# Transformer layer with causal self-attention, cross-attention and routed feed-forward

A Trainium2 kernel in raw Bass, and a series of changes to it. Each change is traced through the code, then its result is given.

The kernel projects the inputs, runs causal self-attention, and then runs the output projection, cross-attention and routed feed-forward row chunk by row chunk, with most matmul operands held as high and low float16 parts. Self-attention handles eight groups of four heads, two groups a lap for four laps, and every engine walks the same numbered steps; a closing stage of a 512-query chunk runs a fixed lag after the chunk's last unit. The tensor engine makes scores and row-maximum tiles in rings of three PSUM slots, the scalar engine exponentiates into a ring of five `probs` tiles, and Pool adds some tiles into `total`. Denominators travel by DMA through `den`, `inv_small`, `inv_rows` and `inv`, after which Pool scales the output. Counting semaphores, with thresholds computed from the lap and the item number, order the engines and the transfers.

## The inputs

The reference program's inputs, by name, type and shape:

~~~text
x: float32 [2, 2048, 512]
ctx_1024: float32 [2, 77, 512]
mask_Bx1x1xS2_ff0: float32 [2, 1, 1, 77]
L0_attn_Wqkv: float32 [1536, 512]
L0_attn_Wout: float32 [512, 512]
L0_attn_bout: float32 [512]
L0_xattn_Wq: float32 [512, 512]
L0_xattn_bq: float32 [512]
L0_xattn_Wk: float32 [512, 512]
L0_xattn_bk: float32 [512]
L0_xattn_Wv: float32 [512, 512]
L0_xattn_bv: float32 [512]
L0_xattn_Wo: float32 [512, 512]
L0_xattn_bo: float32 [512]
L0_ffn_w1: float32 [8, 512, 256]
L0_ffn_b1: float32 [8, 256]
L0_ffn_w2: float32 [8, 256, 512]
L0_ffn_b2: float32 [8, 512]
L0_ffn_centroids: float32 [8, 512]
L0_ffn_w_route: float32 [8, 512]
~~~

## The kernel

This version passes the check below. Parts that the changes do not touch are left out, as marked.

~~~python
from contextlib import ExitStack
import concourse.bass as bass
from concourse import mybir
F32, F16, BF16 = mybir.dt.float32, mybir.dt.float16, mybir.dt.bfloat16
ALU, ACT, AX = mybir.AluOpType, mybir.ActivationFunctionType, mybir.AxisListType
B, T, D, H, DH = 2, 2048, 512, 16, 32
S2 = 77
E, DE = 8, 256
N = B * T
P = 128
KT = D // P
HG = P // DH
NG = H // HG
CH = 512
NC = N // CH
CPB = T // CH
TT = CH // P
FT = E * DE // P
EPS = 1e-5
NEG = -1e9
XS = 32.0
WS = 512.0
UN = 1.0 / (XS * WS)
QK = XS * XS
MASKED = -1e30
TERMS = ((0, 0), (1, 0), (0, 1))
class Count:
    def __init__(self, nc, stack, name, per):
        self.sem, self.per = stack.enter_context(nc.semaphore(name)), per
    def lead(self, engine, made=0):
        engine.sem_inc(self.sem, self.per - made)
    def at(self, lap, k):
        return (lap + 1) * self.per + k + 1
def sems(nc, stack, name, n):
    return [stack.enter_context(nc.semaphore(f"{name}{s}")) for s in range(n)]
def start_stored(sp, *rings):
    for ring in rings:
        for s in ring:
            sp.sem_inc(s, 1)
def stored_at(n):
    return 16 * n + 1
def project(nc, S, xT, wqkvT, ctxT, wk, wv, woutT, wq, wo, w1, w2, centroids, routeT, smalls, bk, bv,
            q_parts, k_parts, v_rows, w_parts, k_blocks, v_ctx):
    OT = 2 * KT
    PER = OT + TT
    NB, NQ, NV, NU = 8, 4, 2, 2
    RAWS = 2
    KVC = B * S2
# ... lines 49 to 55 left out
    NP = len(pieces)
    KEEP = sum(dst is not None for _, dst, _ in pieces)
    SLOTS = [(u, o) for u in range(NC - 1) for o in (2, 6)]
    PIECE_AT = {SLOTS[n]: n for n in range(NP)}
    CTX, CENT = 4, 5
    ITEMS = []
# ... lines 62 to 67 left out
    NUMBER = {item: n for n, item in enumerate(ITEMS)}
    def taken(n):
        who = "act" if ITEMS[n][0] == "key" else "dve"
        return who, sum(("act" if kind == "key" else "dve") == who for kind, _, _ in ITEMS[:n + 1])
    with ExitStack() as stack:
        sb = lambda *a: stack.enter_context(nc.sbuf_tensor(*a))
        sem = lambda name: stack.enter_context(nc.semaphore(name))
# ... lines 75 to 91 left out
        prod = stack.enter_context(nc.psum_tensor("prod", [P, NB, CH], F32))
# ... lines 93 to 107 left out
        def piece_parts(n):
            dst = pieces[n][1]
            return dst if dst is not None else [cut[:, n % RAWS, s] for s in range(2)]
        @block.sync
        def _(sp):
            def load_x(u):
                if u >= NU:
                    sp.wait_ge(x_lo_ready, u - NU + 1)
                sp.dma_start(x_raw[:, u % NU], xT[:, u * CH:(u + 1) * CH].rearrange(
                    "(t p) n -> p t n", p=P)).then_inc(x_loaded[u % NU], 16)
# ... lines 118 to 123 left out
            def store_piece(n):
                if pieces[n][2] is not None:
                    sp.wait_ge(piece_lo, n + 1)
                    sp.dma_start(w_parts[pieces[n][2]], cut[:, n % RAWS]).then_inc(cut_stored[n % RAWS], 16)
# ... lines 128 to 177 left out
            for a in range(RAWS):
                sp.wait_ge(cut_stored[a], 16 * sum(p[2] is not None and n % RAWS == a for n, p in enumerate(pieces)))
            sp.wait_ge(kv_stored, 32)
            sp.wait_ge(small_loaded, 16 * len(smalls))
        @block.gpsimd
        def _(pool):
            nc.gpsimd.memset(S["ident"][:], 0.0).then_inc(consts, 1)
            nc.gpsimd.memset(S["power"][:], -0.5).then_inc(consts, 1)
            nc.gpsimd.memset(blocks[:], 0.0).then_inc(cleared, 1)
            pool.wait_ge(consts, 2)
            nc.gpsimd.affine_select(out=S["ident"][:], in_=S["ident"][:], compare_op=ALU.not_equal, fill=1.0, base=0,
                                    pattern=[[-1, P]], channel_multiplier=1).then_inc(consts, 1)
            pool.wait_ge(squared, 2)
            nc.gpsimd.tensor_tensor(cent_rn[:], cent_ss[:], S["power"][0:E, 0:1], ALU.pow).then_inc(norm_ready, 1)
        @block.scalar
        def _(act):
            def weights(n):
                act.wait_ge(w_loaded[n], 16)
                cols = slice(n * D, (n + 1) * D)
                nc.scalar.activation(w_hi[:, :, cols], w_raw[:, :, cols], ACT.Copy, scale=WS).then_inc(w_hi_ready, 1)
            def split_x(u):
                act.wait_ge(x_loaded[u % NU], 16 * (u // NU + 1))
                if u >= NU:
                    act.wait_ge(prod_ready, NUMBER["v", u - NU, PER - 1] + 1)
                nc.scalar.activation(x_hi[:, u % NU], x_raw[:, u % NU], ACT.Copy, scale=XS).then_inc(x_hi_ready, 1)
# ... lines 203 to 241 left out
        def _(dve):
            def weights(n):
                dve.wait_ge(w_hi_ready, n + 1)
                cols = slice(n * D, (n + 1) * D)
                nc.vector.scalar_tensor_tensor(w_lo[:, :, cols], w_raw[:, :, cols], WS, w_hi[:, :, cols],
                                               ALU.mult, ALU.subtract).then_inc(w_lo_ready, 1)
            def split_x(u):
                dve.wait_ge(x_hi_ready, u + 1)
                nc.vector.scalar_tensor_tensor(x_lo[:, u % NU], x_raw[:, u % NU], XS, x_hi[:, u % NU],
                                               ALU.mult, ALU.subtract).then_inc(x_lo_ready, 1)
            def split_piece(n):
                dve.wait_ge(piece_hi, n + 1)
                hi, lo = piece_parts(n)
                nc.vector.scalar_tensor_tensor(lo, raw[:, n % RAWS], WS, hi, ALU.mult,
                                               ALU.subtract).then_inc(piece_lo, 1)
# ... lines 257 to 260 left out
            for u in range(NC):
# ... lines 262 to 276 left out
                if u == 1:
                    dve.wait_ge(squared, 1)
                    nc.vector.tensor_scalar(cent_ss[:], cent_ss[:], 1e-24, None, ALU.max).then_inc(squared, 1)
                if u == 2:
                    dve.wait_ge(norm_ready, 1)
                    nc.vector.tensor_scalar(cent[:], cent[:], cent_rn[:], None, ALU.mult).then_inc(cent_ready, 1)
                if u == CTX:
                    dve.wait_ge(ctx_loaded, 48)
                    for b in range(B):
                        n = NUMBER["val", u, b]
                        dve.wait_ge(prod_ready, n + 1)
                        nc.vector.tensor_tensor(vals_made[:, b], prod[0:S2, n % NB], bv_bc[:],
                                                ALU.add).then_inc(dve_took, 1)
                if u == CENT:
                    n = NUMBER["cent", u, 0]
# ... lines 292 to 303 left out
            def product(n):
                if n >= NB:
                    who, count = taken(n - NB)
                    pe.wait_ge(act_took if who == "act" else dve_took, count)
                return prod[:, n % NB]
# ... lines 309 to 346 left out
def self_attention(nc, S, x_rows, q_parts, k_parts, v_rows, o_parts, inv_rows):
    NR = 3 * DH
    NM = NR + 2
    GROUPS = B * NG
    LAPS = GROUPS // 2
    KU = [(c, kt) for c in range(CPB) for kt in range((c + 1) * TT)]
    VU = [(c, kt, h) for c, kt in KU for h in range(HG)]
    AUX = []
    LATER = 4
    for c in range(CPB):
        items = [("max", c, (j, h, s)) for j in range(TT) for h in range(HG) for s in range(c + 1)]
        AUX += items[:LATER] + [("rows", c - 1, None)] * (c > 0) + items[LATER:]
    AUX.append(("rows", CPB - 1, None))
    LAST_MAX = [max(n for n, x in enumerate(AUX) if x[:2] == ("max", c)) for c in range(CPB)]
    NKU, NVU, NAUX = len(KU), len(VU), len(AUX)
    POOLED = [[n for n, (k, kt) in enumerate(KU) if k == c and (kt >= c * TT or kt % 3 != 2)]
              for c in range(CPB)]
    ADDS = [n for tiles in POOLED for n in tiles[1:]]
    NP = 5
    RING = 3
    VALUES, SUMS = 4, 6
    TOTALS = 8
    TAKEN = VALUES + 1, TOTALS + 1
    DEN_MOVED = TAKEN[1] + 1
    INVERTED = DEN_MOVED + 6
    INV_STORED = INVERTED + 1
    INV_LOADED = INV_STORED + 4
    SCALED = INV_LOADED + 4
    UPPER = SCALED + 6
    LOWER = UPPER + 2
    STORED = LOWER + 1
    TAIL = STORED + 1
    REFILLED = [TAIL + 20 * c for c in range(CPB)]
    READY = 6
    SCALE = DH ** -0.5 / QK
    LAST_TILE = [max(n for n, k in enumerate(KU) if k[0] == c) for c in range(CPB)]
    CHUNK_OF = {t: c for c, t in enumerate(LAST_TILE)}
    def schedule():
        off = lambda c, kt: max(kt - c * TT, 0) * P
        steps = [0.06 + 0.6 * (CH - off(c, kt)) / CH for c, kt, _ in VU]
        busy = [0.0] * NVU
        for t in LAST_TILE:
            busy[(t * HG + HG - 1 + INVERTED) % NVU] += 0.2
        cost = []
        for what, c, unit in AUX:
            if what == "rows":
                cost.append(1.0 if c < CPB - 1 else 2.0)
            else:
                j, _, s = unit
                cost.append(0.06 + 0.53 * (1.0 if s < c else (j + 1) / TT))
        rate = (sum(cost) + sum(busy)) / sum(steps)
        ends = [sum(cost[:n + 1]) for n in range(NAUX)]
        spent = [sum(rate * a - b for a, b in zip(steps[:u], busy[:u])) for u in range(NVU + 1)]
        def done(u, lead):
            t = spent[u % NVU] + lead + (u // NVU) * ends[-1]
            laps, rest = divmod(t, ends[-1])
            return int(laps) * NAUX + sum(e <= rest + 1e-9 for e in ends)
# ... lines 404 to 415 left out
    DONE = schedule()
    def done_by(p):
        return DONE[p % NVU] + p // NVU * NAUX
    def before(n, ring, per):
        k = n % per
        return n - ring if k >= ring else n - k - 1 - (per - 1 - k) % ring
    def adds_upto(k):
        return k // NKU * len(ADDS) + sum(
            max(sum(n <= k % NKU for n in tiles[1:]), tiles[0] <= k % NKU) for tiles in POOLED if tiles)
    def laps(engine, step):
        for s in range(TAIL):
            step(0, s, 0, None)
        with engine.Fori(0, LAPS - 1) as i:
            for s in range(TAIL, TAIL + 2 * NVU):
                step(i, s, None, None)
        for s in range(TAIL, TAIL + 2 * NVU):
            step(LAPS - 1, s, None, 2 * NVU)
    def unit_at(s, lag, first, end):
        p = s - lag
        return None if (first is not None and p < first) or (end is not None and p >= end) else p
    def tile_at(s, lag, first, end):
        p = unit_at(s, lag, first, end)
        return p // HG if p is not None and p % HG == HG - 1 else None
    def chunk_at(s, lag, first, end):
        k = tile_at(s, lag, first, end)
        return k // NKU * CPB + CHUNK_OF[k % NKU] if k is not None and k % NKU in CHUNK_OF else None
    AHEAD = AUX.index(("rows", 0, None)) + 10
    def aux_at(s, first, end):
        if first is not None:
            reached = [AHEAD + (done_by(TAIL) - AHEAD) * n // TAIL for n in (s, s + 1)]
        else:
            reached = done_by(s), done_by(s + 1)
        return [n for n in range(*reached) if end is None or n < 2 * NAUX]
    with ExitStack() as stack:
        sb = lambda *a: stack.enter_context(nc.sbuf_tensor(*a))
        ps = lambda *a: stack.enter_context(nc.psum_tensor(*a))
        q_pair = [sb(f"q_pair{a}", [NM, CPB, HG, CH], F16) for a in range(2)]
        k_pair = [sb(f"k_pair{a}", [NM, HG, T], F16) for a in range(2)]
        v_sb = [sb(f"v_sb{a}", [P, T // P, P], F32) for a in range(2)]
        probs = sb("probs", [P, NP, HG, CH], F32)
        total = sb("total", [P, 2, HG, CH], F32)
        ones = sb("ones", [P, DH], F32)
        ident_f = sb("ident_f", [P, P], F32)
        ident = sb("ident_bf", [P, P], BF16)
        future_f = sb("future_f", [P, 2, P], F32)
        future = sb("future", [P, 2, P], BF16)
        seg_max = sb("seg_max", [P, 2, HG, TT, CPB], F32)
        row_max = sb("row_max", [P, HG, TT], F32)
        max_rows = sb("max_rows", [HG * TT, 2, 2, P], F16)
        o_raw = sb("o_raw", [P, 2, CH], F32)
        den = sb("den", [P, 2, CH], F32)
        inv_small = sb("inv_small", [P, 2, CH // DH], F32)
        inv = sb("inv", [P, 2, CH], F32)
# ... lines 469 to 474 left out
        made, const_ready, factors_ready = (stack.enter_context(nc.semaphore(s)) for s in
                                            ("made", "const_ready", "factors_ready"))
        qk_loaded = [sems(nc, stack, f"qk_loaded{a}_", CPB) for a in range(2)]
        v_loaded = sems(nc, stack, "v_loaded", 2)
        o_stored = sems(nc, stack, "o_stored", 2)
        rows_moved = sems(nc, stack, "rows_moved", 2)
        den_moved, inv_stored, inv_loaded = (stack.enter_context(nc.semaphore(s)) for s in
                                             ("den_moved", "inv_stored", "inv_loaded"))
        st_ready = Count(nc, stack, "st_ready", 2 * NVU)
        exp_done = Count(nc, stack, "exp_done", 2 * NVU)
        pv_done = Count(nc, stack, "pv_done", 2 * NKU)
        den_ready = Count(nc, stack, "den_ready", 2 * CPB)
        o_taken = Count(nc, stack, "o_taken", 2 * CPB)
        den_taken = Count(nc, stack, "den_taken", 2 * CPB)
# ... lines 489 to 497 left out
        block = stack.enter_context(nc.Block())
        @block.gpsimd
        def _(pool):
            nc.gpsimd.memset(ones[:], 1.0).then_inc(made, 1)
            nc.gpsimd.memset(ident_f[:], 0.0).then_inc(made, 1)
            nc.gpsimd.memset(future_f[:], 0.0).then_inc(made, 1)
            pool.wait_ge(made, 3)
            nc.gpsimd.affine_select(out=ident_f[:], in_=ident_f[:], compare_op=ALU.not_equal, fill=1.0, base=0,
                                    pattern=[[-1, P]], channel_multiplier=1).then_inc(made, 1)
            for n, sign in enumerate((1, -1)):
                nc.gpsimd.affine_select(out=future_f[:, n], in_=future_f[:, n], compare_op=ALU.is_ge, fill=MASKED,
                                        base=0, pattern=[[-sign, P]], channel_multiplier=sign).then_inc(made, 1)
            pool.wait_ge(made, 6)
            nc.gpsimd.tensor_copy(ident[:], ident_f[:]).then_inc(const_ready, 1)
            nc.gpsimd.tensor_copy(future[:], future_f[:]).then_inc(const_ready, 1)
            pool.wait_ge(const_ready, 2)
            nc.gpsimd.memset(k_pair[0][NR:NM], QK).then_inc(factors_ready, 1)
            pool.wait_ge(factors_ready, 1)
            nc.gpsimd.memset(k_pair[1][NR:NM], QK).then_inc(factors_ready, 1)
            pool.wait_ge(factors_ready, 2)
            added.lead(pool)
            scaled.lead(pool)
            split_done.lead(pool)
            def step(i, s, first, end):
                k = tile_at(s, 1, first, end)
                if k is not None and k % NKU in ADDS:
                    c, n = KU[k % NKU][0], adds_upto(k) - 1
                    starts = k % NKU == POOLED[c][1]
                    pool.wait_ge(exp_done.sem, exp_done.at(i, HG * k + HG - 1))
                    off = max(KU[k % NKU][1] - c * TT, 0) * P
                    summed = total[:, c % 2]
                    if starts:
                        pool.wait_ge(den_ready.sem, den_ready.at(i, k // NKU * CPB + c - 2))
                        other = probs[:, (k // NKU * NKU + POOLED[c][0]) % NP]
                    else:
                        pool.wait_ge(added.sem, added.at(i, n - 1))
                        other = summed
                    last = nc.gpsimd.tensor_tensor(summed[:, :, off:], other[:, :, off:], probs[:, k % NP, :, off:],
                                                   ALU.add)
                    if starts and off:
                        last = nc.gpsimd.tensor_copy(summed[:, :, 0:off], other[:, :, 0:off])
                    last.then_inc(added.sem, 1)
                c = chunk_at(s, SCALED, first, end)
                if c is not None:
                    pool.wait_ge(inv_loaded, 16 * (2 * CPB * i + c + 1))
                    pool.wait_ge(split_done.sem, split_done.at(i, c - 1))
                    nc.gpsimd.tensor_tensor(o_sb[:], o_raw[:, c % 2], inv[:, c % 2],
                                            ALU.mult).then_inc(scaled.sem, 1)
                c = chunk_at(s, LOWER, first, end)
                if c is not None:
                    pool.wait_ge(o_hi_done.sem, o_hi_done.at(i, c))
                    nc.gpsimd.tensor_tensor(o_out[:, c % 2, 1], o_sb[:], o_out[:, c % 2, 0],
                                            ALU.subtract).then_inc(split_done.sem, 1)
            laps(pool, step)
        @block.sync
        def _(sp):
            def load(g, a, c):
                b, f = g // NG, (g % NG) * P
                cols = bass.ds(b * T + c * CH, CH)
                for rows, parts, order in ((k_pair[a][:, :, c * CH:(c + 1) * CH], k_parts, (0, 0, 1)),
                                           (q_pair[a][:, c], q_parts, (0, 1, 0))):
                    for r, part in enumerate(order):
                        sp.dma_start(rows[r * DH:(r + 1) * DH],
                                     parts[part, bass.ds(f, P), cols].rearrange("(h p) n -> p h n", p=DH)).then_inc(
                                         qk_loaded[a][c], 16)
                if c == 0:
                    sp.dma_start(v_sb[a][:], v_rows[bass.ds(b * T, T), bass.ds(f, P)].rearrange(
                        "(t p) f -> p t f", p=P)).then_inc(v_loaded[a], 16)
            def turn(i, n):
                c = n // NAUX * CPB + AUX[n % NAUX][1]
                sp.wait_ge(s_read.sem, s_read.at(i, n))
                for part in range(2):
                    sp.dma_start(q_pair[c // CPB % 2][NR + part:NR + part + 1, c % CPB].rearrange("a h n -> a (h n)"),
                                 max_rows[:, c % 2, part]).then_inc(rows_moved[c % 2], 16)
            def step(i, s, first, end):
                for n in aux_at(s, first, end):
                    if AUX[n % NAUX][0] == "rows":
                        turn(i, n)
                if end is not None and s == TAIL:
                    for a in range(2):
                        sp.wait_ge(o_stored[a], stored_at(CPB * (LAPS - 1)))
                    load_rows(sp, S, x_rows, o_parts, 0)
                for c in range(CPB):
                    k = tile_at(s, REFILLED[c], first, end)
                    if k is not None and k % NKU == NKU - 1 and (end is None or k < 0):
                        sp.wait_ge(pv_done.sem, pv_done.at(i, k))
                        load(2 * i + k // NKU + 2, k // NKU % 2, c)
                c = chunk_at(s, DEN_MOVED, first, end)
                if c is not None:
                    sp.wait_ge(den_taken.sem, den_taken.at(i, c))
                    sp.dma_start(inv_small[:, c % 2], den[0:P:DH, c % 2]).then_inc(den_moved, 16)
                c = chunk_at(s, INV_STORED, first, end)
                if c is not None:
                    sp.wait_ge(recips.sem, recips.at(i, c))
                    sp.dma_start(inv_rows[c % 2].rearrange("h (a b) -> (h a) b", b=CH // DH),
                                 inv_small[:, c % 2]).then_inc(inv_stored, 16)
                c = chunk_at(s, INV_LOADED, first, end)
                if c is not None:
                    sp.wait_ge(inv_stored, 16 * (2 * CPB * i + c + 1))
                    sp.dma_start(inv[:, c % 2], inv_rows[c % 2].rearrange("h (a n) -> h a n", a=1).broadcast_to(
                        [HG, DH, CH])).then_inc(inv_loaded, 16)
                c = chunk_at(s, STORED, first, end)
                if c is not None:
                    sp.wait_ge(split_done.sem, split_done.at(i, c))
                    g = 2 * i + c // CPB
                    b, f = g // NG, (g % NG) * P
                    sp.dma_start(o_parts[:, bass.ds(f, P), bass.ds(b * T + c % CPB * CH, CH)].rearrange(
                        "s p n -> p s n"), o_out[:, c % 2]).then_inc(o_stored[c % 2], 16)
# ... lines 606 to 619 left out
        def _(act):
# ... lines 621 to 625 left out
            def upper(i, n):
                k = n // NAUX * CPB + AUX[n % NAUX][1]
                slot = n % (2 * NAUX) % RING
                act.wait_ge(s_ready.sem, s_ready.at(i, n))
                act.wait_ge(rows_moved[k % 2], stored_at(2 * (CPB * i + k // 2)))
                nc.scalar.activation(max_rows[:, k % 2, 0], s_ps[0:HG * TT, slot, 0:P], ACT.Copy,
                                     scale=-1.0 / QK).then_inc(upper_ready.sem, 1)
            def step(i, s, first, end):
                for n in aux_at(s, first, end):
                    if AUX[n % NAUX][0] == "rows":
                        upper(i, n)
                p = unit_at(s, 0, first, end)
                if p is not None:
                    c, kt, h = VU[p % NVU]
                    off = max(kt - c * TT, 0) * P
                    k = p // HG
                    act.wait_ge(st_ready.sem, st_ready.at(i, p))
                    if h == 0:
                        act.wait_ge(pv_done.sem, pv_done.at(i, k - NP))
                        act.wait_ge(added.sem, added.at(i, adds_upto(k - NP) - 1))
                    nc.scalar.activation(probs[:, k % NP, h, off:], st_ps[:, p % (2 * NVU) % RING, off:], ACT.Exp,
                                         scale=SCALE).then_inc(exp_done.sem, 1)
                c = chunk_at(s, TAKEN[0], first, end)
                if c is not None:
                    act.wait_ge(pv_done.sem, pv_done.at(i, c // CPB * NKU + LAST_TILE[c % CPB]))
                    act.wait_ge(scaled.sem, scaled.at(i, c - 2))
                    nc.scalar.activation(o_raw[:, c % 2], o_ps[:], ACT.Copy).then_inc(o_taken.sem, 1)
                c = chunk_at(s, TAKEN[1], first, end)
                if c is not None:
                    act.wait_ge(den_ready.sem, den_ready.at(i, c))
                    nc.scalar.activation(den[:, c % 2], den_ps[:], ACT.Copy, scale=1.0 / XS).then_inc(den_taken.sem, 1)
                c = chunk_at(s, UPPER, first, end)
                if c is not None:
                    act.wait_ge(scaled.sem, scaled.at(i, c))
                    act.wait_ge(o_stored[c % 2], stored_at(CPB * i + c // 2))
                    nc.scalar.activation(o_out[:, c % 2, 0], o_sb[:], ACT.Copy).then_inc(o_hi_done.sem, 1)
            for n in range(AHEAD):
                if AUX[n][0] == "rows":
# ... lines 664 to 666 left out
        def _(dve):
            for count in (s_read, max_ready, recips):
                count.lead(dve)
            def aux(i, n):
                what, c, unit = AUX[n % NAUX]
                slot = n % (2 * NAUX) % RING
                k = n // NAUX * CPB + c
                dve.wait_ge(s_ready.sem, s_ready.at(i, n))
                if what == "rows":
                    dve.wait_ge(upper_ready.sem, upper_ready.at(i, k))
                    nc.vector.scalar_tensor_tensor(max_rows[:, k % 2, 1], s_ps[0:HG * TT, slot, 0:P], -1.0 / QK,
                                                   max_rows[:, k % 2, 0], ALU.mult,
                                                   ALU.subtract).then_inc(s_read.sem, 1)
                    return
                j, h, s = unit
                width = CH if s < c else (j + 1) * P
                nc.vector.reduce_max(seg_max[:, k % 2, h, j, s:s + 1], s_ps[:, slot, 0:width], AX.X).then_inc(s_read.sem, 1)
                if n % NAUX == LAST_MAX[c]:
                    dve.wait_ge(s_read.sem, s_read.at(i, n))
                    nc.vector.reduce_max(row_max[:], seg_max[:, k % 2, :, :, 0:c + 1], AX.X).then_inc(max_ready.sem, 1)
            def step(i, s, first, end):
                for n in aux_at(s, first, end):
                    aux(i, n)
                c = chunk_at(s, INVERTED, first, end)
                if c is not None:
                    dve.wait_ge(den_moved, 16 * (2 * CPB * i + c + 1))
                    nc.vector.reciprocal(inv_small[:, c % 2], inv_small[:, c % 2]).then_inc(recips.sem, 1)
            for n in range(AHEAD):
                aux(0, n)
            laps(dve, step)
        @block.tensor
        def _(pe):
            for count in (st_ready, pv_done, den_ready, s_ready):
                count.lead(pe)
            def aux(i, n):
                what, c, unit = AUX[n % NAUX]
                k = n // NAUX * CPB + c
                slot, a = n % (2 * NAUX) % RING, k // CPB % 2
                pe.wait_ge(s_read.sem, s_read.at(i, before(n, RING, 2 * NAUX)))
                if what == "rows":
                    pe.wait_ge(max_ready.sem, max_ready.at(i, k))
                    nc.tensor.transpose(s_ps[0:HG * TT, slot, 0:P], row_max[:].rearrange("p h j -> p (h j)"),
                                        ident_f[:]).then_inc(s_ready.sem, 1)
                    return
                j, h, s = unit
                if j == h == s == 0:
                    pe.wait_ge(qk_loaded[a][c], 6 * 16 * (i + k // (2 * CPB) + 1))
                width = CH if s < c else (j + 1) * P
                diagonal = s == c
                last = nc.tensor.matmul(s_ps[:, slot, 0:width], q_pair[a][0:NR, c, h, j * P:(j + 1) * P],
                                        k_pair[a][0:NR, h, s * CH:s * CH + width], start=True, stop=not diagonal)
                if diagonal:
                    last = nc.tensor.matmul(s_ps[:, slot, width - P:width], ident[:], future[:, 0],
                                            start=False, stop=True)
                last.then_inc(s_ready.sem, 1)
            def scores(i, p):
                c, kt, h = VU[p % NVU]
                a, slot = p // NVU % 2, p % (2 * NVU) % RING
                if kt == h == 0:
                    k = p // NVU * CPB + c
                    pe.wait_ge(rows_moved[k % 2], stored_at(2 * (CPB * i + k // 2 + 1)))
                off = max(kt - c * TT, 0) * P
                pe.wait_ge(exp_done.sem, exp_done.at(i, before(p, RING, 2 * NVU)))
                diagonal = kt >= c * TT
                last = nc.tensor.matmul(st_ps[:, slot, off:], k_pair[a][:, h, kt * P:(kt + 1) * P],
                                        q_pair[a][:, c, h, off:], start=True, stop=not diagonal)
                if diagonal:
                    last = nc.tensor.matmul(st_ps[:, slot, off:off + P], ident[:], future[:, 1], start=False, stop=True)
                last.then_inc(st_ready.sem, 1)
            heads = [slice(h * DH, (h + 1) * DH) for h in range(HG)]
            def values(i, k):
                c, kt = KU[k % NKU]
                a, off = k // NKU % 2, max(kt - c * TT, 0) * P
                final = k % NKU == LAST_TILE[c]
                if kt == 0:
                    if c == 0:
                        pe.wait_ge(v_loaded[a], 16 * (i + k // (2 * NKU) + 1))
                    pe.wait_ge(o_taken.sem, o_taken.at(i, k // NKU * CPB + c - 1))
                pe.wait_ge(exp_done.sem, exp_done.at(i, HG * k + HG - 1))
                for h, out in enumerate(heads):
                    last = nc.tensor.matmul(o_ps[out, off:], v_sb[a][:, kt, out], probs[:, k % NP, h, off:],
                                            start=(kt == 0), stop=final)
                if k % NKU in POOLED[c]:
                    last.then_inc(pv_done.sem, 1)
            def sums(i, k):
# ... lines 752 to 755 left out
                if opens:
                    pe.wait_ge(den_taken.sem, den_taken.at(i, k // NKU * CPB + c - 1))
                for h, out in enumerate(heads):
                    last = nc.tensor.matmul(den_ps[out, :], ones[:], probs[:, k % NP, h], start=opens, stop=False)
                last.then_inc(pv_done.sem, 1)
            def totals(i, c):
                opens = all(n in POOLED[c % CPB] for n, (x, _) in enumerate(KU) if x == c % CPB)
                if opens:
                    pe.wait_ge(den_taken.sem, den_taken.at(i, c - 1))
                pe.wait_ge(added.sem, added.at(i, adds_upto(c // CPB * NKU + LAST_TILE[c % CPB]) - 1))
                for h, out in enumerate(heads):
                    last = nc.tensor.matmul(den_ps[out, :], ones[:], total[:, c % 2, h], start=opens, stop=True)
                last.then_inc(den_ready.sem, 1)
            def step(i, s, first, end):
                p = unit_at(s, 0, first, end)
                if p is not None:
                    scores(i, p)
                todo = aux_at(s, first, end)
                for n in todo[:1]:
                    aux(i, n)
                k = tile_at(s, VALUES, first, end)
                if k is not None:
                    values(i, k)
                k = tile_at(s, SUMS, first, end)
                if k is not None:
                    sums(i, k)
                c = chunk_at(s, TOTALS, first, end)
                if c is not None:
                    totals(i, c)
                for n in todo[1:]:
                    aux(i, n)
# ... lines 787 to 791 left out
def load_rows(sp, S, x_rows, o_parts, n):
    rows = bass.ds(n * CH, CH)
    sp.dma_start(S["x1"][:], x_rows[rows, :].rearrange("(j p) d -> p j d", p=P)).then_inc(S["x_loaded"], 16)
    sp.dma_start(S["oT"][:], o_parts[:, :, rows].rearrange("s (t p) n -> p s t n", p=P)).then_inc(S["oT_loaded"], 16)
def chains(nc, W, S, weights, x_rows, o_parts, mask, k_blocks, v_ctx, out):
    KS = HG * S2
    SCALE = DH ** -0.5
    USES = (["dve"] * TT + ["dve"] * TT + ["act"] * KT + ["dve"] * (TT * NG)
# ... lines 800 to 802 left out
    AT_S = AT_Q + KT
    AT_PV = AT_S + TT * NG
    AT_O = AT_PV + (HG + 1) * NG
    AT_TURN = [AT_PV + max(g * (HG + 1) - 1, 0) for g in range(NG)]
    AT_VAL = [AT_TURN[g + 1] + HG for g in range(NG - 1)] + [AT_O - 1]
    AT_T2 = AT_O + TT
    AT_R = AT_T2 + TT
    AT_G = AT_R + 1
    NUSE, CB, FB = len(USES), 4, 4
    UNITS = []
# ... lines 813 to 815 left out
    NUNIT = len(UNITS)
    F_USES = ["act" if kind == "hidden" else "dve" for kind, _, _ in UNITS]
    assert 2 * NUSE % CB == 0 and 2 * NUNIT % FB == 0
    PLAN = [("out", 1), ("norm1", 2), ("turn1", 3), ("query", 1), ("scores0", 3), ("scores1", 7), ("scores2", 7),
            ("scores3", 6), ("probs0", 0), ("probs1", 1), ("pv0", 1), ("probs2", 0), ("pv1", 1), ("probs3", 0),
            ("pv2", 3), ("pv3", 1), ("out2", 6), ("norm2", 3), ("turn2", 2), ("route", 4), ("gate", 0)]
    STAGES, FILL = zip(*PLAN)
    assert sum(FILL) == NUNIT
    FROM = [sum(FILL[:n]) for n in range(len(FILL))]
    LOOPED = (NC - 2) // 2
# ... lines 826 to 829 left out
    def turned(g):
        return W["work"][0:S2, g % 2].rearrange("p (h n) -> p h n", h=HG)
    def nth(uses, k):
        return uses[:k].count(uses[k])
    with ExitStack() as stack:
        sb = lambda *a: stack.enter_context(nc.sbuf_tensor(*a))
# ... lines 836 to 846 left out
        cps = stack.enter_context(nc.psum_tensor("cps", [P, CB, CH], F32))
        fps = stack.enter_context(nc.psum_tensor("fps", [P, FB, CH], F32))
        def count(name, per):
            return Count(nc, stack, name, 2 * per)
        def sem(name):
            return stack.enter_context(nc.semaphore(name))
# ... lines 853 to 876 left out
        def at(c, i, u, k):
            return c.at(i, u * (c.per // 2) + k)
        def chunk(i, u):
            return 2 * i + u + 1
        def parity(u):
            return 1 - u
        def program(chain, experts=None, finish=None):
            def slot(i, u, with_chain=True, with_experts=True):
                for n, stage in enumerate(STAGES):
                    if with_chain:
# ... lines 887 to 892 left out
            return slot
        def run(engine, slot, weights_used=False):
            slot(-1, 1, with_experts=False)
            if weights_used:
# ... lines 897 to 902 left out
        def lead(engine, chain_counts, expert_counts):
            for c in chain_counts:
                c.lead(engine, made=c.per // 2)
            for c in expert_counts:
                c.lead(engine)
# ... lines 908 to 916 left out
            def load_next(i, u):
                sp.wait_ge(dve_read.sem, at(dve_read, i, u, nth(USES, AT_O + TT - 1)))
                load_rows(sp, S, x_rows, o_parts, chunk(i, u) + 1)
                load_context(chunk(i, u) + 1)
            def store(i, u):
                sp.wait_ge(normed3.sem, at(normed3, i, u, TT - 1))
                sp.dma_start(out[bass.ds((chunk(i, u) - 1) * CH, CH), :].rearrange("(j p) d -> p j d", p=P),
                             x2[u][:]).then_inc(stored[u], 16)
# ... lines 925 to 937 left out
        @block.gpsimd
        def _(pool):
            lead(pool, (biased, rooted, probs_ready, norm_rooted), (rooted3,))
            def add_row(row, c):
                nc.gpsimd.tensor_tensor(x1[:], x1[:], row[:].rearrange("p (a n) -> p a n", a=1).broadcast_to(
                    [P, TT, D]), ALU.add).then_inc(c.sem, 1)
            def root(var, c, width):
                nc.gpsimd.tensor_tensor(var, var, power[:, 0:width], ALU.pow).then_inc(c.sem, 1)
            def chain(i, u, stage):
                if stage == "out":
                    pool.wait_ge(x_loaded, 16 * (chunk(i, u) + 1))
                    add_row(W["bout_bc"], biased)
                    pool.wait_ge(varied.sem, at(varied, i, u, 0))
                    root(rstd[:], rooted, TT)
                elif stage == "turn1":
                    pool.wait_ge(c_ready.sem, at(c_ready, i, u, AT_T1 + TT - 1))
                    add_row(W["bo_bc"], biased)
                elif stage.startswith("scores"):
                    at_end = int(stage[-1])
                    for j in ([at_end - 1] if at_end else []) + ([at_end] if at_end == TT - 1 else []):
                        pool.wait_ge(inverted.sem, at(inverted, i, u, j))
                        nc.gpsimd.tensor_tensor(soft[:, j], soft[:, j], ssum[:, j, :].rearrange(
                            "p (h a) -> p h a", a=1).broadcast_to([P, H, S2]), ALU.mult).then_inc(probs_ready.sem, 1)
                elif stage == "out2":
                    pool.wait_ge(varied.sem, at(varied, i, u, 1))
                    root(rstd[:], rooted, TT)
                elif stage == "route":
                    pool.wait_ge(square_held.sem, at(square_held, i, u, 0))
                    nc.gpsimd.tensor_tensor(rnorm[:], square[:], power[:, 0:TT], ALU.pow).then_inc(norm_rooted.sem, 1)
            def finish(i, u):
                pool.wait_ge(varied3.sem, at(varied3, i, u, 0))
                root(rstd3[:], rooted3, TT)
            run(pool, program(chain, finish=finish))
# ... lines 971 to 973 left out
            def wait_product(i, u, k):
                act.wait_ge(c_ready.sem, at(c_ready, i, u, k))
                return cps[:, (u * NUSE + k) % CB]
# ... lines 977 to 1023 left out
        def _(dve):
            lead(dve, (dve_read, summed, spread, varied, normed, masked, smaxed, shifted, ssummed, inverted,
                       square_held, routed), (h_hi, h_lo, added, summed3, spread3, varied3, normed3))
            def wait_product(i, u, k):
                dve.wait_ge(c_ready.sem, at(c_ready, i, u, k))
                return cps[:, (u * NUSE + k) % CB]
            def lo_part(i, u, k, hi_index, dst, hi):
# ... lines 1031 to 1034 left out
                nc.vector.scalar_tensor_tensor(dst, bank, XS, hi, ALU.mult, ALU.subtract).then_inc(dve_read.sem, 1)
            def spreads(rows, st, ag, rs, c, i, u, which, source, k0):
                c_sum, c_spread, c_var, _, _ = c
                for j in range(TT):
                    if j > 0:
                        dve.wait_ge(c_sum.sem, at(c_sum, i, u, which * TT + j - 1))
                    dve.wait_ge(source.sem, at(source, i, u, k0 + j))
                    nc.vector.bn_stats(st[:, j], rows[:, j]).then_inc(c_sum.sem, 1)
                    if j > 0:
                        nc.vector.bn_aggr(ag[:, j - 1], st[:, j - 1]).then_inc(c_spread.sem, 1)
# ... lines 1045 to 1049 left out
                nc.vector.tensor_scalar(rs[:, TT - 1:TT], ag[:, TT - 1:TT, 1], EPS, None,
                                        ALU.add).then_inc(c_var.sem, 1)
            def norm(rows, ag, rs, c, i, u, which):
                c_root, c_norm = c[3:]
                dve.wait_ge(c_root.sem, at(c_root, i, u, which))
# ... lines 1055 to 1058 left out
            def softmax_start(i, u, j):
                for g in range(NG):
                    bank = wait_product(i, u, AT_S + j * NG + g)
                    nc.vector.scalar_tensor_tensor(
                        soft[:, j, g * HG:(g + 1) * HG], bank[:, 0:KS].rearrange("p (h s) -> p h s", h=HG), SCALE,
                        mask_sb[:].rearrange("p (a s) -> p a s", a=1).broadcast_to([P, HG, S2]), ALU.mult,
                        ALU.add).then_inc(dve_read.sem, 1)
                dve.wait_ge(dve_read.sem, at(dve_read, i, u, nth(USES, AT_S + j * NG + NG - 1)))
                nc.vector.reduce_max(smax[:, j], soft[:, j], AX.X).then_inc(smaxed.sem, 1)
                dve.wait_ge(smaxed.sem, at(smaxed, i, u, j))
                nc.vector.tensor_tensor(soft[:, j], soft[:, j], smax[:, j].rearrange("p (h a) -> p h a", a=1)
                                        .broadcast_to([P, H, S2]), ALU.subtract).then_inc(shifted.sem, 1)
            def softmax_end(i, u, j):
                dve.wait_ge(exped.sem, at(exped, i, u, j))
                nc.vector.reduce_sum(ssum[:, j], soft[:, j], AX.X).then_inc(ssummed.sem, 1)
                dve.wait_ge(ssummed.sem, at(ssummed, i, u, j))
                nc.vector.reciprocal(ssum[:, j], ssum[:, j]).then_inc(inverted.sem, 1)
# ... lines 1076 to 1178 left out
            def finish(i, u):
                c = summed3, spread3, varied3, rooted3, normed3
                spreads(x2[u], stats3, agg3, rstd3, c, i, u, 0, added, E * TT)
                norm(x2[u], agg3, rstd3, c, i, u, 0)
# ... lines 1183 to 1291 left out
def layer(nc, x_rows, xT, ctxT, mask, wqkvT, woutT, bout, wq, bq, wk, bk, wv, bv, wo, bo, w1, b1, w2, b2, centroids,
          routeT, out):
    dram = lambda name, shape, dt: nc.dram_tensor(name, shape, dt).ap()
# ... lines 1295 to 1299 left out
    with ExitStack() as stack:
        S = lasting(nc, stack)
# ... lines 1302 to 1307 left out
def lasting(nc, stack):
    S = {}
    for name, shape, dt in (("x1", [P, TT, D], F32), ("oT", [P, 2, KT, CH], F16), ("ident", [P, P], F32),
                            ("power", [P, H], F32), ("bout_bc", [P, D], F32), ("bo_bc", [P, D], F32),
                            ("bq_sb", [P, KT], F32), ("b1_sb", [P, FT], F32), ("b2_sb", [E, D], F32)):
        S[name] = stack.enter_context(nc.sbuf_tensor("keep_" + name, shape, dt))
    for name, shape in (("wout_p", [P, KT, D]), ("wq_p", [P, KT, D]), ("wo_p", [P, KT, D]),
                        ("route_p", [P, KT, 2 * E])):
        S[name] = [stack.enter_context(nc.sbuf_tensor(f"{name}_{s}", shape, F16)) for s in ("hi", "lo")]
    for name in ("x_loaded", "oT_loaded"):
        S[name] = stack.enter_context(nc.semaphore("half_" + name))
    return S
def second_half(nc, S, x_rows, o_parts, mask, w_parts, k_blocks, v_ctx, out):
    with ExitStack() as stack:
        W = dict(S)
        def resident(name, shape, dt):
            W[name] = stack.enter_context(nc.sbuf_tensor(name, shape, dt))
        for name, shape in (("w1_p", [P, KT, E * DE]), ("w2_p", [P, FT, D])):
            W[name] = [stack.enter_context(nc.sbuf_tensor(f"{name}_{s}", shape, F16)) for s in ("hi", "lo")]
        resident("work", [P, 2, TT * D], F32)
        for name, shape, dt in (("x2", [P, TT, D], F32), ("x2T", [P, 2, KT, CH], F16)):
            W[name] = [stack.enter_context(nc.sbuf_tensor(f"{name}_{a}", shape, dt)) for a in range(2)]
# ... lines 1330 to 1337 left out
_INPUTS = ["x", "ctx_1024", "mask_Bx1x1xS2_ff0", "L0_attn_Wqkv", "L0_attn_Wout", "L0_attn_bout", "L0_xattn_Wq",
           "L0_xattn_bq", "L0_xattn_Wk", "L0_xattn_bk", "L0_xattn_Wv", "L0_xattn_bv", "L0_xattn_Wo", "L0_xattn_bo",
           "L0_ffn_w1", "L0_ffn_b1", "L0_ffn_w2", "L0_ffn_b2", "L0_ffn_centroids", "L0_ffn_w_route"]
def kernel(**inputs):
# ... lines 1342 to 1356 left out
    handles = {k: nc.dram_tensor(f"{k}_in", v.shape, F32, kind="ExternalInput").ap() for k, v in arrays.items()}
    out = nc.dram_tensor("out", [N, D], F32, kind="ExternalOutput").ap()
# ... lines 1359 to 1362 left out
~~~

## The check

Each version is built for the chip and then run in the instruction-level simulator with its race detector on. The run must end, and the outputs must be finite and agree with the reference within bounds. A version can fail by a data race (a PSUM bank conflict among them), a semaphore race, a deadlock, NaN or inf, wrong values, a read of memory that it has not written, or a refusal by the build. The simulator fills memory that was never written with NaN and refuses most reads of bytes that still belong to an earlier tile.

## Change 1, to the kernel above

~~~diff
--- before.py
+++ after.py
@@ -368,15 +368,15 @@
     TOTALS = 8
     TAKEN = VALUES + 1, TOTALS + 1
     DEN_MOVED = TAKEN[1] + 1
-    INVERTED = DEN_MOVED + 6
-    INV_STORED = INVERTED + 1
-    INV_LOADED = INV_STORED + 4
-    SCALED = INV_LOADED + 4
-    UPPER = SCALED + 6
-    LOWER = UPPER + 2
-    STORED = LOWER + 1
+    INVERTED = DEN_MOVED + 8
+    INV_STORED = INVERTED + 2
+    INV_LOADED = INV_STORED + 6
+    SCALED = INV_LOADED + 8
+    UPPER = SCALED + 8
+    LOWER = UPPER + 3
+    STORED = LOWER + 2
     TAIL = STORED + 1
-    REFILLED = [TAIL + 20 * c for c in range(CPB)]
+    REFILLED = [50, 83, 90, 97]
     READY = 6
     SCALE = DH ** -0.5 / QK
     LAST_TILE = [max(n for n, k in enumerate(KU) if k[0] == c) for c in range(CPB)]
@@ -560,7 +560,7 @@
                         sp.dma_start(rows[r * DH:(r + 1) * DH],
                                      parts[part, bass.ds(f, P), cols].rearrange("(h p) n -> p h n", p=DH)).then_inc(
                                          qk_loaded[a][c], 16)
-                if c == 0:
+                if c == CPB - 1:
                     sp.dma_start(v_sb[a][:], v_rows[bass.ds(b * T, T), bass.ds(f, P)].rearrange(
                         "(t p) f -> p t f", p=P)).then_inc(v_loaded[a], 16)
             def turn(i, n):
~~~

The change lengthens the lags from `INVERTED` to `STORED`, which moves `TAIL`, sets `REFILLED` to four fixed lags, and loads `v_sb` with the last chunk's refill instead of the first's. Two things are to be checked: whether each wait on `inv_loaded` can be met only by the loads up to its own chunk, and whether every chunk of `q_pair`, `k_pair` and `v_sb` is loaded exactly once per group.

Chunk 3 of a lap ends at unit 159 and chunk 4 at unit 175, sixteen steps apart. With the new lags SP issues their loads of `inv` at steps 185 and 201, and Pool waits for 64 on `inv_loaded` for chunk 3 at step 193. SP learns that Pool passed that wait from `split_done` in its `STORED` branch, which for chunk 3 is step 159 + 47 = 206, after the second load.

The chunk 4 load itself waits back through `inv_stored`, `recips`, `den_moved` and `den_taken`. The scalar engine's `scaled` wait before that `den_taken` is for chunk 2, and Pool's last add for chunk 4 is at step 176. Nothing there waits for Pool's wait at step 193 to pass. The DMA page of the Trainium skill says that two DMAs in flight on one semaphore can fill each other's counts, so chunk 4's increments can satisfy chunk 3's wait.

All four `REFILLED` lags exceed `TAIL` = 48, so each lap but the last refills at `k` = -1 and 39, groups 2i+1 and 2i+2, and the last at -1 alone, once per chunk, with `v_sb` once at `c == CPB - 1`. The shared `inv_loaded` count is a semaphore race.

Verdict: it fails with a semaphore race.

Result: the version failed with a semaphore race.

~~~text
SemaphoreRace: SP (I-3185) increments semaphore 157:inv_loaded from 64 to 80 and is not ordered after Pool (I-2478)'s wait for it >= 64, which can be met by SP (I-3172) (incremented it to 64) and also by this update: on hardware the wait may pass after either.
~~~

## Change 2, to the kernel above

~~~diff
--- before.py
+++ after.py
@@ -368,13 +368,13 @@
     TOTALS = 8
     TAKEN = VALUES + 1, TOTALS + 1
     DEN_MOVED = TAKEN[1] + 1
-    INVERTED = DEN_MOVED + 6
-    INV_STORED = INVERTED + 1
-    INV_LOADED = INV_STORED + 4
-    SCALED = INV_LOADED + 4
-    UPPER = SCALED + 6
-    LOWER = UPPER + 2
-    STORED = LOWER + 1
+    INVERTED = DEN_MOVED + 8
+    INV_STORED = INVERTED + 2
+    INV_LOADED = INV_STORED + 6
+    SCALED = INV_LOADED + 8
+    UPPER = SCALED + 8
+    LOWER = UPPER + 3
+    STORED = LOWER + 2
     TAIL = STORED + 1
     REFILLED = [TAIL + 20 * c for c in range(CPB)]
     READY = 6
@@ -478,8 +478,7 @@
         v_loaded = sems(nc, stack, "v_loaded", 2)
         o_stored = sems(nc, stack, "o_stored", 2)
         rows_moved = sems(nc, stack, "rows_moved", 2)
-        den_moved, inv_stored, inv_loaded = (stack.enter_context(nc.semaphore(s)) for s in
-                                             ("den_moved", "inv_stored", "inv_loaded"))
+        den_moved, inv_stored, inv_loaded = (sems(nc, stack, s, 2) for s in ("den_moved", "inv_stored", "inv_loaded"))
         st_ready = Count(nc, stack, "st_ready", 2 * NVU)
         exp_done = Count(nc, stack, "exp_done", 2 * NVU)
         pv_done = Count(nc, stack, "pv_done", 2 * NKU)
@@ -539,7 +538,7 @@
                     last.then_inc(added.sem, 1)
                 c = chunk_at(s, SCALED, first, end)
                 if c is not None:
-                    pool.wait_ge(inv_loaded, 16 * (2 * CPB * i + c + 1))
+                    pool.wait_ge(inv_loaded[c % 2], 16 * (CPB * i + c // 2 + 1))
                     pool.wait_ge(split_done.sem, split_done.at(i, c - 1))
                     nc.gpsimd.tensor_tensor(o_sb[:], o_raw[:, c % 2], inv[:, c % 2],
                                             ALU.mult).then_inc(scaled.sem, 1)
@@ -582,20 +581,6 @@
                     if k is not None and k % NKU == NKU - 1 and (end is None or k < 0):
                         sp.wait_ge(pv_done.sem, pv_done.at(i, k))
                         load(2 * i + k // NKU + 2, k // NKU % 2, c)
-                c = chunk_at(s, DEN_MOVED, first, end)
-                if c is not None:
-                    sp.wait_ge(den_taken.sem, den_taken.at(i, c))
-                    sp.dma_start(inv_small[:, c % 2], den[0:P:DH, c % 2]).then_inc(den_moved, 16)
-                c = chunk_at(s, INV_STORED, first, end)
-                if c is not None:
-                    sp.wait_ge(recips.sem, recips.at(i, c))
-                    sp.dma_start(inv_rows[c % 2].rearrange("h (a b) -> (h a) b", b=CH // DH),
-                                 inv_small[:, c % 2]).then_inc(inv_stored, 16)
-                c = chunk_at(s, INV_LOADED, first, end)
-                if c is not None:
-                    sp.wait_ge(inv_stored, 16 * (2 * CPB * i + c + 1))
-                    sp.dma_start(inv[:, c % 2], inv_rows[c % 2].rearrange("h (a n) -> h a n", a=1).broadcast_to(
-                        [HG, DH, CH])).then_inc(inv_loaded, 16)
                 c = chunk_at(s, STORED, first, end)
                 if c is not None:
                     sp.wait_ge(split_done.sem, split_done.at(i, c))
@@ -654,6 +639,20 @@
                 if c is not None:
                     act.wait_ge(den_ready.sem, den_ready.at(i, c))
                     nc.scalar.activation(den[:, c % 2], den_ps[:], ACT.Copy, scale=1.0 / XS).then_inc(den_taken.sem, 1)
+                c = chunk_at(s, DEN_MOVED, first, end)
+                if c is not None:
+                    act.wait_ge(den_taken.sem, den_taken.at(i, c))
+                    act.dma_start(inv_small[:, c % 2], den[0:P:DH, c % 2]).then_inc(den_moved[c % 2], 16)
+                c = chunk_at(s, INV_STORED, first, end)
+                if c is not None:
+                    act.wait_ge(recips.sem, recips.at(i, c))
+                    act.dma_start(inv_rows[c % 2].rearrange("h (a b) -> (h a) b", b=CH // DH),
+                                 inv_small[:, c % 2]).then_inc(inv_stored[c % 2], 16)
+                c = chunk_at(s, INV_LOADED, first, end)
+                if c is not None:
+                    act.wait_ge(inv_stored[c % 2], 16 * (CPB * i + c // 2 + 1))
+                    act.dma_start(inv[:, c % 2], inv_rows[c % 2].rearrange("h (a n) -> h a n", a=1).broadcast_to(
+                        [HG, DH, CH])).then_inc(inv_loaded[c % 2], 16)
                 c = chunk_at(s, UPPER, first, end)
                 if c is not None:
                     act.wait_ge(scaled.sem, scaled.at(i, c))
@@ -689,7 +688,7 @@
                     aux(i, n)
                 c = chunk_at(s, INVERTED, first, end)
                 if c is not None:
-                    dve.wait_ge(den_moved, 16 * (2 * CPB * i + c + 1))
+                    dve.wait_ge(den_moved[c % 2], 16 * (CPB * i + c // 2 + 1))
                     nc.vector.reciprocal(inv_small[:, c % 2], inv_small[:, c % 2]).then_inc(recips.sem, 1)
             for n in range(AHEAD):
                 aux(0, n)
~~~

The change moves the three reciprocal transfers from the sync queue to the scalar queue, gives `den_moved`, `inv_stored` and `inv_loaded` one semaphore per chunk parity, and lengthens the lags from `INVERTED` to `STORED`. Two things are to be checked: whether the scalar engine's new waits can all be met in its program order, and whether each half of `inv_small` and `inv` is rewritten only after its last reader.

For a chunk whose last unit is p, the scalar engine produces `den_taken` at step p+9 and waits for it at p+10, where it issues the move of `den`. It waits for `recips` at p+20; the vector engine makes that at p+18 from `den_moved`. It waits for `inv_stored[c % 2]` at p+26, having issued that store at p+20. Besides `den_moved`, up to step p+18 the vector engine waits on the scalar engine directly only for `upper` items of those steps, and `scores` needs exponentials at least two units back. Every new wait therefore looks to a smaller step, and no circle forms.

The same half returns with chunk c+2, whose last unit is at least 48 later (159 to 207). Its move into `inv_small` is issued at p+58 or later, after the scalar engine waited at p+26 for the store that read the half. For `inv`, `TAKEN[0]` of chunk c+2 waits for `scaled.at(i, c - 2)`, chunk c's multiply, and the load follows 21 steps later on the same queue. That wait also keeps chunk c+2's increment of `inv_loaded[c % 2]` behind Pool's wait for chunk c.

Verdict: it passes the check.

Result: the version passed the check.

## Change 3, on top of change 2

~~~diff
--- before.py
+++ after.py
@@ -457,8 +457,10 @@
         ones = sb("ones", [P, DH], F32)
         ident_f = sb("ident_f", [P, P], F32)
         ident = sb("ident_bf", [P, P], BF16)
-        future_f = sb("future_f", [P, 2, P], F32)
-        future = sb("future", [P, 2, P], BF16)
+        future_f = sb("future_f", [P, P], F32)
+        future = sb("future", [P, P], BF16)
+        later = sb("later", [P, CH], F32)
+        ticked, scratch = sb("ticked", [P, TT * HG], F32), sb("scratch", [P, CH], BF16)
         seg_max = sb("seg_max", [P, 2, HG, TT, CPB], F32)
         row_max = sb("row_max", [P, HG, TT], F32)
         max_rows = sb("max_rows", [HG * TT, 2, 2, P], F16)
@@ -500,13 +502,14 @@
             nc.gpsimd.memset(ones[:], 1.0).then_inc(made, 1)
             nc.gpsimd.memset(ident_f[:], 0.0).then_inc(made, 1)
             nc.gpsimd.memset(future_f[:], 0.0).then_inc(made, 1)
-            pool.wait_ge(made, 3)
+            nc.gpsimd.memset(later[:], 0.0).then_inc(made, 1)
+            pool.wait_ge(made, 4)
             nc.gpsimd.affine_select(out=ident_f[:], in_=ident_f[:], compare_op=ALU.not_equal, fill=1.0, base=0,
                                     pattern=[[-1, P]], channel_multiplier=1).then_inc(made, 1)
-            for n, sign in enumerate((1, -1)):
-                nc.gpsimd.affine_select(out=future_f[:, n], in_=future_f[:, n], compare_op=ALU.is_ge, fill=MASKED,
+            for masked, sign in ((later[:, CH - P:CH], 1), (future_f[:], -1)):
+                nc.gpsimd.affine_select(out=masked, in_=masked, compare_op=ALU.is_ge, fill=MASKED,
                                         base=0, pattern=[[-sign, P]], channel_multiplier=sign).then_inc(made, 1)
-            pool.wait_ge(made, 6)
+            pool.wait_ge(made, 7)
             nc.gpsimd.tensor_copy(ident[:], ident_f[:]).then_inc(const_ready, 1)
             nc.gpsimd.tensor_copy(future[:], future_f[:]).then_inc(const_ready, 1)
             pool.wait_ge(const_ready, 2)
@@ -678,8 +681,15 @@
                                                    ALU.subtract).then_inc(s_read.sem, 1)
                     return
                 j, h, s = unit
-                width = CH if s < c else (j + 1) * P
-                nc.vector.reduce_max(seg_max[:, k % 2, h, j, s:s + 1], s_ps[:, slot, 0:width], AX.X).then_inc(s_read.sem, 1)
+                highest = seg_max[:, k % 2, h, j, s:s + 1]
+                if s < c:
+                    nc.vector.reduce_max(highest, s_ps[:, slot], AX.X).then_inc(s_read.sem, 1)
+                else:
+                    width = (j + 1) * P
+                    nc.vector.memset(ticked[:, j * HG + h:j * HG + h + 1], 0.0)
+                    nc.vector.tensor_tensor_reduce(scratch[:, 0:width], s_ps[:, slot, 0:width],
+                                                   later[:, CH - width:CH], 1.0, MASKED, ALU.add, ALU.max,
+                                                   highest).then_inc(s_read.sem, 1)
                 if n % NAUX == LAST_MAX[c]:
                     dve.wait_ge(s_read.sem, s_read.at(i, n))
                     nc.vector.reduce_max(row_max[:], seg_max[:, k % 2, :, :, 0:c + 1], AX.X).then_inc(max_ready.sem, 1)
@@ -690,6 +700,7 @@
                 if c is not None:
                     dve.wait_ge(den_moved[c % 2], 16 * (CPB * i + c // 2 + 1))
                     nc.vector.reciprocal(inv_small[:, c % 2], inv_small[:, c % 2]).then_inc(recips.sem, 1)
+            dve.wait_ge(made, 7)
             for n in range(AHEAD):
                 aux(0, n)
             laps(dve, step)
@@ -711,13 +722,9 @@
                 if j == h == s == 0:
                     pe.wait_ge(qk_loaded[a][c], 6 * 16 * (i + k // (2 * CPB) + 1))
                 width = CH if s < c else (j + 1) * P
-                diagonal = s == c
-                last = nc.tensor.matmul(s_ps[:, slot, 0:width], q_pair[a][0:NR, c, h, j * P:(j + 1) * P],
-                                        k_pair[a][0:NR, h, s * CH:s * CH + width], start=True, stop=not diagonal)
-                if diagonal:
-                    last = nc.tensor.matmul(s_ps[:, slot, width - P:width], ident[:], future[:, 0],
-                                            start=False, stop=True)
-                last.then_inc(s_ready.sem, 1)
+                nc.tensor.matmul(s_ps[:, slot, 0:width], q_pair[a][0:NR, c, h, j * P:(j + 1) * P],
+                                 k_pair[a][0:NR, h, s * CH:s * CH + width], start=True,
+                                 stop=True).then_inc(s_ready.sem, 1)
             def scores(i, p):
                 c, kt, h = VU[p % NVU]
                 a, slot = p // NVU % 2, p % (2 * NVU) % RING
@@ -730,7 +737,7 @@
                 last = nc.tensor.matmul(st_ps[:, slot, off:], k_pair[a][:, h, kt * P:(kt + 1) * P],
                                         q_pair[a][:, c, h, off:], start=True, stop=not diagonal)
                 if diagonal:
-                    last = nc.tensor.matmul(st_ps[:, slot, off:off + P], ident[:], future[:, 1], start=False, stop=True)
+                    last = nc.tensor.matmul(st_ps[:, slot, off:off + P], ident[:], future[:], start=False, stop=True)
                 last.then_inc(st_ready.sem, 1)
             heads = [slice(h * DH, (h + 1) * DH) for h in range(HG)]
             def values(i, k):
~~~

The change drops the mask matmul from the diagonal score tiles in the tensor engine's `aux` and lets a vector `tensor_tensor_reduce` add `later` and take the maximum, its elementwise result going to `scratch`. Two things are to be checked: whether `later[:, CH - width:CH]` masks exactly the future keys of each diagonal tile, and whether successive writes to `scratch` are ordered against one another.

`later` is zero except in its last 128 columns, where `affine_select` keeps a value if partition minus column is at least zero and otherwise fills `MASKED`. In a diagonal tile partitions are queries and `width` is (j + 1) * 128. The slice `later[:, CH - width:CH]` therefore ends with that triangle over keys j*128 onward, and zeros cover the earlier keys. `dve.wait_ge(made, 7)` covers the four memsets and three selects, so the mask is right.

Items 0 and 1 of `AUX` are both diagonal tiles of width 128, and both write `scratch[:, 0:128]`. Between item 0's reduce and item 1's stand only item 1's wait on `s_ready` and a memset of another buffer. The matmul behind that signal waits for `before(1, 3, 328)` = -3, which the lead already satisfies; item 3 is the first whose matmul waits for item 0. No semaphore places the second write after the first.

The diff gives `scratch` no reader, so on a chip no value would suffer. The check's race detector still finds two unordered writes of the same bytes.

Verdict: it fails with a data race.

Result: the version failed with a data race.

~~~text
RaceCondition: Single-core race (core 0)
WRITE(scratch) without proper synchronization with prior op WRITE(scratch) which is DVE instruction #127, but this WRITE is only synchronized with DVE instructions through #125.
Prior Instruction I-6257 : DVE TENSOR_TENSOR_REDUCE_ADD_MAX out=[dt.bfloat16@scratch_set:[[512, 128], [1, 128]], dt.float32@seg_max_set:[[128, 128], [1, 1]]] in=[dt.float32@s_ps_set:[[1536, 128], [1, 128]], dt.float32@later_set+384:[[512, 128], [1, 128]], -1000000000000000000000000000000, 1] isa_opcode=174 verify=True op_name=TENSOR_TENSOR_REDUCE_ADD_MAX rd1_en=True subdim=0 shape=CustomDveShape.TTSS imm2=0.0 row=1 perf_max=0 stateful=False 
[cut]
~~~
